# A change to a kernel

A Trainium2 kernel in raw Bass. Each change is traced through the code before it is run; then its result is given, and at the end why.

## The inputs

From the reference program:

~~~python
kernel_name = 'mk_conv_attn_hybrid_d2_conv_nchw128_r4_58730a'
~~~

The reference program's inputs, by name, type and shape:

~~~text
x: float32 [8, 32, 16, 16]
L0_conv_w_dw: float32 [16, 1, 5, 5]
L0_conv_ln_w: float32 [16]
L0_conv_w_off: float32 [3, 16]
L0_conv_wq: float32 [32, 32]
L0_conv_wk: float32 [32, 32]
L0_conv_wv: float32 [32, 32]
L0_conv_wo: float32 [32, 32]
L0_conv_rpe: float32 [4, 31, 31]
L1_ffn_gate_w: float32 [16, 32]
L1_ffn_gate_b: float32 [16]
L1_ffn_weight1: float32 [16, 33, 128]
L1_ffn_weight2: float32 [16, 129, 32]
~~~

## The kernel

This version passes the check below. Parts that the changes do not touch are left out, as marked.

~~~python
from contextlib import ExitStack
import numpy as np
import concourse.bass as bass
from concourse import mybir
F32 = mybir.dt.float32
BF16 = mybir.dt.bfloat16
U32 = mybir.dt.uint32
ALU = mybir.AluOpType
ACT = mybir.ActivationFunctionType
AX = mybir.AxisListType
P = 128
B, C = 8, 32
IMG = 16
M = IMG * IMG
NHALF = M // P
G = 2
GC = C // G
HG = 2
DH = C // (G * HG)
KS, STRIDE, PAD = 5, 4, 2
PADIMG = IMG + 2 * PAD
NK = IMG // STRIDE
N = NK * NK
RPE = 2 * IMG - 1
RPAD = RPE + 1
MAXSHIFT = 4
WIN = IMG + 1 + MAXSHIFT
NE, HID = 16, 128
E4 = P // C
EQ = NE // E4
TOPK = 8
NT = 2
B4 = B // NT
EPS = 1e-5
BUSY = {
    "xn_ready": 45, "off_ready": 22, "off_blk_ready": 28, "w_smp_ready": 6, "xs_ready": 8,
    "t1_ready": 2, "t1_second": 3, "g_low_ready": 4,
    "chosen_ready": 0, "pooled_ready": 10, "hidden_ready": 6, "out2_ready": 5,
}
QK_SCALE = float(DH) ** -0.5
OFFSET = 1.0 / NK * 0.5 * (IMG - 1)
SCORE_BOUND = float(C)
TAKEN = -3e38
SQRT_SET, LN_EXP_SET, GELU_SET = 3, 6, 10
SHUT = 2.0 ** 40
PX = P + B4
def columns(*widths):
    places, at = {}, 0
    for name, width in widths:
        places[name] = (at, at + width)
        at += width
    return places, at
CONST_COLS, NCONST = columns(
# ... lines 54 to 58 left out
CONST_CUTS = (0, CONST_COLS["ident"][0], CONST_COLS["same_b4"][0], CONST_COLS["shut"][0], NCONST)
WEIGHT_COLS, NWEIGHT = columns(
    ("wq", G * C), ("dw", KS * KS), ("ln_w", 1), ("w_off", 3), ("wkvo", 3 * G * C), ("rpe", G * HG * RPAD),
    ("gate_w", NE), ("gate_b", 1), ("bias1", NE), ("bias2", C))
WEIGHT_CUT = WEIGHT_COLS["wkvo"][0]
def table_columns():
    half = 0.5 * (IMG - 1)
    at = half * ((0.5 / IMG * 2 - 1) - ((np.arange(NK) + 0.5) / NK * 2 - 1)) + IMG - 1
    least = np.floor(at - OFFSET).astype(int)
    assert (np.floor(at + OFFSET) - least).max() <= MAXSHIFT
    return least.tolist(), at - least
def shape_constants():
    c = np.zeros((P, NCONST), np.float32)
    def put(name, a):
        lo, hi = CONST_COLS[name]
        c[:, lo:hi] = np.broadcast_to(np.asarray(a, np.float64).reshape(len(a), -1), (P, hi - lo))
# ... lines 75 to 87 left out
    ref_y, ref_x = np.repeat(ref, NK), np.tile(ref, NK)
# ... lines 89 to 102 left out
def build(nc, x_in, consts_in, weights_in, w1_in, w2_in, out):
    with ExitStack() as ctx:
        def sb(name, shape, dt=F32):
            return ctx.enter_context(nc.sbuf_tensor(name, shape, dt))
        def sem(name):
            return ctx.enter_context(nc.semaphore(name))
        ps = ctx.enter_context(nc.psum_tensor("ps", [P, 8 * 512], F32))
        def bank(n, cols=512):
            return ps[:, 512 * n:512 * n + cols]
# ... lines 112 to 116 left out
        def const(name):
            lo, hi = CONST_COLS[name]
            return cst[:, lo:hi]
        def weight(name):
            lo, hi = WEIGHT_COLS[name]
            return wts[:, lo:hi]
        ident, same_b = const("ident"), const("same_b")
        wq = weight("wq").rearrange("p (g o) -> p g o", g=G)
        wkvo = weight("wkvo").rearrange("p (w g o) -> p w g o", w=3, g=G)
        stats = sb("stats", [P, G, 6])
        meanvar = sb("meanvar", [P, G, 2])
        gn_std = sb("gn_std", [P, G])
        gn_rstd = sb("gn_rstd", [P, G])
# ... lines 130 to 132 left out
        wblk = sb("wblk", [P, 3, G, G, B, GC])
# ... lines 134 to 194 left out
        e_fold = sb("e_fold", [P, B4, M])
# ... lines 196 to 206 left out
        e_tok = sb("e_tok", [P, B, NHALF, M])
# ... lines 208 to 232 left out
        early_ot_ps = ps[:, 512 + M:1024]
        late_sums_ps = ps[:, 6 * 512:8 * 512].rearrange("p (q m) -> p q m", q=NHALF)[:, :, 0:P]
        late_ot_ps = [ps[:, 512 * n + M:512 * n + M + P] for n in (6, 0)]
# ... lines 236 to 245 left out
        voc_ps = [bank(4 + g, NT * PX).rearrange("p (t x) -> p t x", t=NT) for g in range(G)]
        u_ps = bank(2).rearrange("p (t h b c) -> p t h b c", t=NT, h=NHALF, b=B4)
        pickt_ps = [bank(n, P) for n in (5, 7)]
        recrow_ps = bank(6, P)[0:C]
        out2_ps = bank(7, C)
        pool_ps = bank(4, P)[0:C]
        cen_ps = bank(6, G * N)
        var_ps = bank(7, G * N)
        tx_ps = ps[:, 7 * 512 + 64:7 * 512 + 64 + G]
        lg_ps = ps[:, 3072:4096].rearrange("p (h g t k j) -> p h g t k j", h=NHALF, g=G, t=NT, k=HG)
        hid_ps = bank(3, P).rearrange("p (q e b) -> p q e b", q=EQ, e=E4)
        first_banks, second_banks = [(4, 5), (2, 3)], (6, 7)
        late_ps = ps[:, 1024:3072].rearrange("p (b h q) -> p b h q", b=B4, h=NHALF)
        def banks(pair, cols):
            return ps[:, 512 * pair[0]:512 * pair[0] + 1024].rearrange("p (b q) -> p b q", b=2)[:, :, 0:cols]
        x_loaded = [sem(f"x_loaded{g}") for g in range(G)]
        const_loaded = [sem(f"const_loaded{n}") for n in range(4)]
        weights_loaded = [sem(f"weights_loaded{n}") for n in range(2)]
        w1_loaded, w2_loaded = sem("w1_loaded"), sem("w2_loaded")
        stored = sem("stored")
        dve_step, pool_step = sem("dve_step"), sem("pool_step")
        gn_var_ready, gn_std_ready, xn_ready = sem("gn_var_ready"), sem("gn_std_ready"), sem("xn_ready")
        wq_ready, wkvo_ready, gate_blk_ready = sem("wq_ready"), sem("wkvo_ready"), sem("gate_blk_ready")
        back_to_n_ready = sem("back_to_n_ready")
        rpe_blk_ready, qpad_zeroed = sem("rpe_blk_ready"), sem("qpad_zeroed")
# ... lines 271 to 274 left out
        off_ready = sem("off_ready")
        centered, squared, var_done = sem("centered"), sem("squared"), sem("var_done")
        off_std_ready, off_n_ready = sem("off_std_ready"), sem("off_n_ready")
        off_blk_ready, off_done = sem("off_blk_ready"), sem("off_done")
# ... lines 279 to 281 left out
        w_smp_ready = sem("w_smp_ready")
        hat_rel_ready, masks_ready, taps_ready = sem("hat_rel_ready"), sem("masks_ready"), sem("taps_ready")
        sampled, xs_ready = sem("sampled"), sem("xs_ready")
# ... lines 285 to 302 left out
        scores_done, exp_ready = sem("scores_done"), sem("exp_ready")
        sums_done, sum_c_ready, ot_done, ut_ready = sem("sums_done"), sem("sum_c_ready"), sem("ot_done"), sem("ut_ready")
        folded_ready, u_sq_late_ready = sem("folded_ready"), sem("u_sq_late_ready")
# ... lines 306 to 317 left out
        def conv_view(g, i):
            rows = qpad_ps[g][:, STRIDE * i:STRIDE * i + KS, :]
            return bass.AP(tensor=rows.tensor, offset=rows.offset,
                           ap=[list(rows.ap[0]), [STRIDE, NK], [PADIMG, KS], [1, KS]])
        def hidden_diagonal():
            first = hidden_blk[:, :, 0, 0, :]
            return bass.AP(tensor=first.tensor, offset=first.offset,
                           ap=[list(first.ap[0]), [E4 * E4 * B, EQ], [E4 * B + B, E4], [1, B]])
        block = ctx.enter_context(nc.Block())
        def tap(engine, product, g, h, window, shift, weights, x0=0):
            return engine.tensor_tensor(
                product[:, g, :, 8 * h:8 * h + 8, x0:],
                window[:, 16 * h:16 * h + 16, x0 + shift:IMG + shift].rearrange("p (y h) x -> p h y x", h=HG),
                weights[:, g, x0:].unsqueeze(1).unsqueeze(1).to_broadcast([P, HG, 8, IMG - x0]), ALU.mult)
        def by_image(a):
            return a[:, :, 0:P].rearrange("p t (b c) -> p t b c", c=C)
        def centred_ps(h):
            return by_image(att_ps[h])
        def by_denominator(engine, h, t):
            def images(a):
                return a[:, h].rearrange("p (g t b) n -> p g t b n", g=G, t=NT)[:, :, t]
            sums = d_rec[:, h].rearrange("p (g t b) -> p g t b", g=G, t=NT)[:, :, t]
            return engine.tensor_tensor(images(d_prob), images(d_exp), sums.unsqueeze(3).to_broadcast([P, G, B, N]),
                                        ALU.mult)
        @block.sync
        def _(sp):
            def load_const(n):
                cols = slice(CONST_CUTS[n], CONST_CUTS[n + 1])
                sp.dma_start(cst[:, cols], consts_in[:, cols]).then_inc(const_loaded[n], 16)
            sp.dma_start(x_sb[:, 0, :], x_in[0]).then_inc(x_loaded[0], 16)
            load_const(0)
            load_const(1)
            sp.dma_start(wts[:, WEIGHT_CUT:], weights_in[:, WEIGHT_CUT:]).then_inc(weights_loaded[1], 16)
            load_const(2)
            load_const(3)
            sp.dma_start(w1_sb[:, :, :], w1_in).then_inc(w1_loaded, 16)
            for t in range(NT):
                for b in range(B4):
                    sp.dma_start(x_nat[C * b:C * b + C, t, :],
                                 x_in[:, GC * (B4 * t + b):GC * (B4 * t + b) + GC, :]).then_inc(x_nat_loaded, 16)
            sp.wait_ge(y_ready, 1)
            sp.dma_start(out[0], y_sb[:, 0, :]).then_inc(stored, 16)
            sp.wait_ge(stored, 32)
        @block.gpsimd
        def _(pool):
            steps = [0]
            def link(ins):
                steps[0] += 1
                ins.then_inc(pool_step, 1)
                pool.wait_ge(pool_step, steps[0])
            nc.gpsimd.memset(ln_sq[:, :, :, C:C + 1], EPS).then_inc(eps_set, 1)
            nc.gpsimd.memset(ones[:, :], 1.0).then_inc(ones_set, 1)
            nc.gpsimd.memset(left[:, :, :, :, 0:1], 0.0).then_inc(left_edge_zeroed, 1)
            nc.gpsimd.memset(pooled[:, :, :, :], 0.0).then_inc(pooled_zeroed, 1)
            nc.gpsimd.memset(hidden_blk[:, :, :, :, :], 0.0).then_inc(hidden_zeroed, 1)
            def blocks(dst, src, n_groups, width):
                return nc.gpsimd.tensor_tensor(
                    dst, src.unsqueeze(2).to_broadcast([P, n_groups, B, width]),
                    same_b.unsqueeze(1).unsqueeze(3).to_broadcast([P, n_groups, B, width]), ALU.mult)
            pool.wait_ge(weights_loaded[0], 16)
            pool.wait_ge(const_loaded[0], 16)
            blocks(wblk[:, 0, 1], wq[:, 1].rearrange("p (g o) -> p g o", g=G), G, GC).then_inc(wq_ready, 1)
            pool.wait_ge(weights_loaded[1], 16)
            pool.wait_ge(const_loaded[2], 16)
            same_b4 = const("same_b4").rearrange("p (t b) -> p t b", t=NT)
            rpe = weight("rpe").rearrange("p (g k) -> p g k", g=G)
            nc.gpsimd.tensor_tensor(
                rpe_blk[:, :, :, :], rpe.unsqueeze(2).to_broadcast([P, G, 4, HG * RPAD]),
                const("minus_b4").unsqueeze(1).unsqueeze(3).to_broadcast([P, G, 4, HG * RPAD]),
                ALU.mult).then_inc(rpe_blk_ready, 1)
            link(nc.gpsimd.tensor_scalar(wk_s[:, :, :], wkvo[:, 0], QK_SCALE, None, ALU.mult))
            for g in range(G):
                blocks(wblk[:, 1, g], wk_s[:, g].rearrange("p (g o) -> p g o", g=G), G, GC).then_inc(wkvo_ready, 1)
                blocks(wblk[:, 2, g], wkvo[:, 1, g].rearrange("p (g o) -> p g o", g=G), G, GC).then_inc(wkvo_ready, 1)
            pool.wait_ge(const_loaded[1], 16)
            nc.gpsimd.tensor_copy(back_to_n[:, :].rearrange("p (r x) -> p x r", x=NK),
                                  ident.rearrange("p (x r) -> p x r", x=NK)).then_inc(back_to_n_ready, 1)
            pool.wait_ge(off_n_ready, 1)
            nc.gpsimd.tensor_tensor(
                gate_blk[:, :, :, :], weight("gate_w").unsqueeze(1).unsqueeze(3).to_broadcast([P, NT, NE, B]),
                same_b4.unsqueeze(2).to_broadcast([P, NT, NE, B]), ALU.mult).then_inc(gate_blk_ready, 1)
            pool.wait_ge(wo_c_ready, 1)
            image = same_b.rearrange("p (t b) -> p t b", t=NT)
            for g in range(G):
                nc.gpsimd.tensor_tensor(
                    by_image(woblk_c[:, g]), wo_c[:, g].unsqueeze(1).unsqueeze(1).to_broadcast([P, NT, B4, C]),
                    image.unsqueeze(3).to_broadcast([P, NT, B4, C]), ALU.mult).then_inc(wkvo_ready, 1)
            pool.wait_ge(txh_ready, 1)
            link(nc.gpsimd.tensor_scalar(tx[:, :], txh[:, :], -OFFSET, const("ref_x"), ALU.mult, ALU.add))
            for g in range(G):
                last = nc.gpsimd.tensor_scalar(over[:, g, :], const("steps"), tx[:, g:g + 1], None, ALU.is_le)
            link(last)
            link(nc.gpsimd.tensor_tensor(odd_over[:, :], over[:, :, 0], over[:, :, 1], ALU.subtract))
            nc.gpsimd.tensor_tensor(odd[:, :], odd_over[:, :], over[:, :, 2], ALU.add).then_inc(masks_ready, 1)
            link(nc.gpsimd.tensor_tensor(pairs[:, :, :], over[:, :, 0::2], over[:, :, 1::2], ALU.add))
            link(nc.gpsimd.tensor_tensor(whole[:, :], pairs[:, :, 0], pairs[:, :, 1], ALU.add))
# ... lines 414 to 417 left out
            for h in range(NHALF):
                pool.wait_ge(hat_smp_ready, 2 + h)
                nc.gpsimd.tensor_tensor(w_smp[:, h], hat_smp[:, h], hat_smp[:, 2], ALU.mult).then_inc(w_smp_ready, 1)
            link(nc.gpsimd.tensor_scalar(tap_prev[:, :, :], dist[:, :, :], -1.0, 0.0, ALU.mult, ALU.max))
            link(nc.gpsimd.tensor_tensor(tap_both[:, :, :], tap_next[:, :, :], tap_prev[:, :, :], ALU.add))
            nc.gpsimd.tensor_scalar(tap_here[:, :, :], tap_both[:, :, :], -1.0, 1.0, ALU.mult,
                                    ALU.add).then_inc(taps_ready, 1)
            pool.wait_ge(win_copied, 1)
            pool.wait_ge(taps_ready, 1)
            for h in range(NHALF):
                tap(nc.gpsimd, left, 0, h, win, -1, tap_prev, 1).then_inc(part_ready[0], 1)
                tap(nc.gpsimd, right, 0, h, win, 1, tap_next).then_inc(part_ready[0], 1)
                tap(nc.gpsimd, here, 0, h, win, 0, tap_here).then_inc(part_ready[0], 1)
            for g in range(G):
                nc.gpsimd.tensor_scalar(woblk_c[:, g, :, P:PX], image, wo_sum[:, g:g + 1], 1.0 / C, ALU.mult,
                                        ALU.mult).then_inc(wkvo_ready, 1)
            pool.wait_ge(d_rec_ready, 1)
            for t in range(NT):
                by_denominator(nc.gpsimd, 0, t).then_inc(d_prob_ready[0], 1)
            for h in range(NHALF):
                pool.wait_ge(ln_c_ready, h + 1)
                nc.gpsimd.tensor_tensor(
                    by_image(x_tok[:, h]), by_image(ln_c[:, h]),
                    ln_c[:, h, :, P:PX].unsqueeze(3).to_broadcast([P, NT, B4, C]), ALU.add).then_inc(x_tok_ready, 1)
        @block.scalar
        def _(act):
            act.dma_start(x_sb[:, 1, :], x_in[1]).then_inc(x_loaded[1], 16)
            act.dma_start(wts[:, 0:WEIGHT_CUT], weights_in[:, 0:WEIGHT_CUT]).then_inc(weights_loaded[0], 16)
            def load_table(functions):
                nc.scalar.add_instruction(mybir.InstLoadActFuncSet(
                    name=nc.get_next_instruction_name(), act_func_set_id=functions, ins=[], outs=[]))
            load_table(SQRT_SET)
            act.dma_start(w2_sb[:, :, :], w2_in[:, 0:HID, :].rearrange("e h o -> h e o")).then_inc(w2_loaded, 16)
            act.wait_ge(const_loaded[0], 16)
            act.wait_ge(gn_var_ready, 1)
            nc.scalar.activation(gn_std[:, :], meanvar[:, :, 1], ACT.Sqrt, bias=const("eps")).then_inc(gn_std_ready, 1)
            def copy_q(g):
                act.wait_ge(off_ready, g + 1)
                nc.scalar.activation(q_sb[:, g].rearrange("p (y x) -> p y x", y=IMG), q_ps[g],
                                     ACT.Copy).then_inc(q_copied, 1)
            act.wait_ge(xn_turned, 1)
            nc.scalar.activation(xn_tok[:, :, :, :], xnt_ps, ACT.Copy, scale=0.5).then_inc(xn_tok_copied, 1)
            copy_q(0)
            act.wait_ge(centered, 1)
            nc.scalar.activation(off_sq[:, :], cen_ps, ACT.Square).then_inc(squared, 1)
            act.wait_ge(var_done, 1)
            nc.scalar.activation(off_std[:, :], var_ps, ACT.Sqrt, bias=const("eps")).then_inc(off_std_ready, 1)
            load_table(GELU_SET)
            act.wait_ge(off_n_ready, 1)
            nc.scalar.activation(off_blk[:, :, :, :], off_nblk[:, :, :, :], ACT.Gelu).then_inc(off_blk_ready, 1)
            copy_q(1)
            for j in range(2):
# ... lines 470 to 473 left out
            def distance(a, k, axis, place):
                act.wait_ge(points_ready, axis + 1)
                return nc.scalar.activation(a[:, k], points[:, axis], ACT.Abs, bias=const(place)[:, k:k + 1],
                                            scale=-1.0)
            for k in range(4):
                distance(a_rel, k, 0, "at_row").then_inc(a_rel_ready, 1)
            def hat(k, after):
                act.wait_ge(a_smp_ready, after)
                return nc.scalar.activation(hat_smp[:, k], a_smp[:, k], ACT.Relu, bias=1.0, scale=-1.0)
# ... lines 483 to 493 left out
            def copy_heads(w, ready):
                for hh in range(HG):
                    nc.scalar.activation(kv[:, w, :, :, hh], kv_ps[w].rearrange("p g (t j) -> p g t j", t=NT), ACT.Copy,
                                         scale=const("head")[:, hh:hh + 1]).then_inc(ready, 1)
            act.wait_ge(k_done, 1)
            copy_heads(0, k_ready)
# ... lines 500 to 511 left out
            def inverse_root(k, h):
                act.wait_ge(ln_ss_ready, NHALF * k + h + 1)
                nc.scalar.activation(ln_log[:, k, h], ln_ss[:, k, h], ACT.Ln,
                                     scale=1.0 / C if k else 1.0).then_inc(ln_log_ready, 1)
                act.wait_ge(ln_log_ready, NHALF * k + h + 1)
                nc.scalar.activation(ln_rstd[:, k, h], ln_log[:, k, h], ACT.Exp, scale=-0.5).then_inc(ln_rstd_ready, 1)
            def square_centred(h):
                act.wait_ge(att_done, h + 1)
                nc.scalar.activation(ln_sq[:, h, :, 0:C].rearrange("p (t b) c -> p t b c", t=NT), centred_ps(h), ACT.Square,
                                     scale=float(C) ** -0.5).then_inc(ln_sq_ready, 1)
            def keep_centred(h):
                nc.scalar.activation(ln_c[:, h], att_ps[h], ACT.Copy).then_inc(ln_c_ready, 1)
# ... lines 524 to 528 left out
            act.wait_ge(t1_turned, 1)
            nc.scalar.activation(t1_t[:, :, 0:P], t1t_ps, ACT.Copy).then_inc(t1_copied[0], 1)
            act.wait_ge(t1_ready, 1 + NT)
            keep_centred(1)
            def exponent(dst, scores):
                return nc.scalar.activation(dst, scores, ACT.Exp, bias=const("bound"))
            for h in range(NHALF):
                act.wait_ge(scores_done, h + 1)
                exponent(e_tok[:, 0:2, h], banks(first_banks[h], M)).then_inc(exp_ready, 1)
            act.wait_ge(scores_done, 3)
            exponent(e_tok[:, 2:4].rearrange("p b h q -> p b (h q)"), banks(second_banks, 512)).then_inc(exp_ready, 1)
            act.wait_ge(scores_done, 4)
            exponent(e_tok[:, B4:, 0], late_ps[:, :, 0]).then_inc(exp_ready, 1)
            for q in range(NHALF):
                queries = slice(P * q, P * q + P)
                exponent(e_tok[:, B4:, 1, queries], late_ps[:, :, 1, queries]).then_inc(exp_ready, 1)
            def square(dst, src, scale=1.0):
                return nc.scalar.activation(dst, src, ACT.Square, scale=scale)
            act.wait_ge(ut_ready, 1)
            square(sum_sq[:, 0], early_sum_ps, EPS ** 0.5).then_inc(sum_sq_ready, 1)
            square(u_sq[:, 0], ut[:, 0]).then_inc(u_sq_ready, 1)
            act.wait_ge(ut_ready, 2)
            square(u_sq[:, 1, 0:P], ut[:, 1, 0:P]).then_inc(u_sq_ready, 1)
            square(sum_sq[:, 1, 0:P], late_sums_ps[:, 0], EPS ** 0.5).then_inc(sum_sq_ready, 1)
            act.wait_ge(sum_c_ready, 3)
            square(sum_sq[:, 1, P:], late_sums_ps[:, 1], EPS ** 0.5).then_inc(sum_sq_ready, 1)
            for h in range(NHALF):
                inverse_root(1, h)
            nc.scalar.activation(sum_log[:, 0], early_sum_ps, ACT.Ln).then_inc(sum_log_ready, 1)
            nc.scalar.activation(sum_log[:, 1].rearrange("p (q m) -> p q m", q=NHALF), late_sums_ps, ACT.Ln).then_inc(
                sum_log_ready, 1)
            act.wait_ge(g_done, 2)
# ... lines 561 to 572 left out
            act.wait_ge(y_ready, 2)
            act.dma_start(out[1], y_sb[:, 1, :]).then_inc(stored, 16)
        @block.tensor
        def _(pe):
            mm = nc.tensor.matmul
            def nx_rows(nx):
                return slice(nx * P // NK, (nx + 1) * P // NK)
            def keep_busy(wait, n_bank):
                for _ in range(BUSY[wait]):
                    mm(bank(n_bank, P), zeros[:, :], zeros[:, :], start=True, stop=True)
            pe.wait_ge(zeros_set, 1)
            keep_busy("xn_ready", 7)
            pe.wait_ge(wq_ready, 2)
            pe.wait_ge(qpad_zeroed, 1)
            for g in range(G):
                for gi in range(G):
                    pe.wait_ge(xn_ready, gi + 1)
                    last = mm(q_ps[g], wblk[:, 0, gi, g].rearrange("p b o -> p (b o)"),
                              xn[:, gi].rearrange("p (y x) -> p y x", y=IMG), start=(gi == 0), stop=(gi == G - 1))
                last.then_inc(q_done, 1)
            pe.wait_ge(const_loaded[1], 16)
            for h in range(NHALF):
                for g in range(G):
                    last = nc.tensor.transpose(xnt_ps[:, h, g], xn[:, g, h * P:(h + 1) * P], ident)
            last.then_inc(xn_turned, 1)
            keep_busy("off_ready", 7)
            pe.wait_ge(off_ready, G)
            mm(cen_ps, const("center"), off[:, :], start=True, stop=True).then_inc(centered, 1)
            pe.wait_ge(squared, 1)
            mm(var_ps, const("avg"), off_sq[:, :], start=True, stop=True).then_inc(var_done, 1)
            pe.wait_ge(const_loaded[3], 16)
            mm(off_ps[2].rearrange("p (g b n) -> p g b n", g=G, b=B), const("shut"),
               same_b.unsqueeze(1).unsqueeze(3).to_broadcast([P, G, B, N]), start=True, stop=False)
            keep_busy("off_blk_ready", 5)
            pe.wait_ge(off_blk_ready, 1)
            pe.wait_ge(xn_tok_copied, 1)
            cols = off_blk[:, :, :, :].rearrange("p g b n -> p (g b n)")
            def offset(j, start=True):
                return mm(off_ps[j], weight("w_off")[:, j:j + 1].to_broadcast([P, P]), cols, start=start, stop=True)
# ... lines 612 to 617 left out
            last.then_inc(off_done, 1)
            offset(2, start=False).then_inc(off_done, 1)
            pe.wait_ge(rpe_blk_ready, 1)
            pe.wait_ge(q_copied, G)
# ... lines 622 to 632 left out
            for h in range(NHALF):
                pe.wait_ge(w_smp_ready, h + 1)
                for g in range(G):
                    last = mm(xs_ps[:, g], xn_tok[:, h, g], w_smp[:, h, g * P:(g + 1) * P],
# ... lines 637 to 641 left out
            def project(w):
                for g in range(G):
                    for gi in range(G):
                        last = mm(kv_ps[w][:, g], wblk[:, 1 + w, gi, g].rearrange("p b o -> p (b o)"), xs[:, gi],
                                  start=(gi == 0), stop=(gi == G - 1))
                return last
            def turn_on(part, g, h, start=False):
                for hh in range(HG):
                    last = mm(lg_ps[:, h, g, :, hh], part[:, g, hh, 8 * h:8 * h + 8].rearrange("p y x -> p (y x)"),
                              back_to_n[:, :].rearrange("p (t j) -> p t j", t=NT), start=(start and hh == 0),
                              stop=True, is_transpose=True, skip_group_check=True)
                return last
# ... lines 654 to 656 left out
            def by_keys(h):
                for g in range(G):
                    mm(lg_ps[:, h, g].rearrange("p t k j -> p (t k j)"), q_sb[:, g, h * P:(h + 1) * P],
                       kv[:, 0, g].rearrange("p t k j -> p (t k j)"), start=False, stop=False, skip_group_check=True)
# ... lines 661 to 695 left out
            def turn_prob(h, t):
                pe.wait_ge(d_prob_ready[h], t + 1)
                for g in range(G):
                    first = NT * B * g + B * t
                    last = nc.tensor.transpose(
                        pt_ps[h][t][:, g], d_prob[:, h, first:first + B].rearrange("p b n -> p (b n)"), ident)
                last.then_inc(prob_turned, 1)
            def gather(h, t):
                pe.wait_ge(prob_copied[h], t + 1)
                for g in range(G):
                    last = mm(att_ps[h][:, t], prob_t[:, h, g, t], vo_c[:, g, t], start=False, stop=(g == G - 1),
                              skip_group_check=True)
                return last
# ... lines 709 to 718 left out
            def turn_half(out, rows, h):
                for t in range(NT):
                    last = mm(out[:, t, h * P:(h + 1) * P], rows[:, h, t, 0:P], ident,
                              start=(h == 0 and t == 0), stop=True, is_transpose=True, skip_group_check=True)
                return last
            def turn_t1(out, h, t):
                return nc.tensor.transpose(out, t1_rows[:, h, P * t:P * t + P], ident)
# ... lines 726 to 733 left out
            for t in range(NT):
                pe.wait_ge(t1_ready, 2 + t)
                turn_t1(t1t_late_ps[t], 1, t).then_inc(t1_turned, 1)
            def score(scores, b, h, start=True):
                rows = slice(C * (b % B4), C * (b % B4) + C)
                return mm(scores, t1_t[rows, b // B4, h * P:(h + 1) * P], t1_t[rows, b // B4, :], start=start,
                          stop=True, skip_group_check=True)
            def score_first(h):
                for b in range(2):
                    last = score(bank(first_banks[h][b], M), b, h)
                return last
            def score_second(h):
                for b in range(2, 4):
                    last = score(bank(second_banks[b - 2])[:, M * h:M * h + M], b, h, start=(h == 0))
                return last
            def attend(out, b, h, queries, start, stop):
                return mm(out[C * (b % B4):C * (b % B4) + C], t1[:, h, b], e_tok[:, b, h, queries], start=start, stop=stop,
                          skip_group_check=True)
            def add_up(out, b, e, start, stop):
                return mm(out[C * (b % B4):C * (b % B4) + C], ones[:, :], e, start=start, stop=stop,
                          skip_group_check=True)
            def turn_squares(squares, t, h, start=False):
                return mm(sq_ps[h][:, P * t:P * t + P], squares[:, t, h * P:(h + 1) * P], ident, start=start, stop=True,
                          is_transpose=True, skip_group_check=True)
            def turn_back(t):
                for h in range(NHALF):
                    last = mm(bank(2)[:, M * t + h * P:M * t + (h + 1) * P], ut[:, t, h * P:(h + 1) * P], ident,
                              start=(t == 0 and h == 0), stop=True, is_transpose=True, skip_group_check=True)
                return last
            def raw_logits(t, h, start=False):
                return mm(raw_ps[:, h].rearrange("p e b -> p (e b)"), ut[:, t, h * P:(h + 1) * P],
                          gate_blk[:, t].rearrange("p e b -> p (e b)"), start=start, stop=(t == NT - 1),
                          skip_group_check=True)
            for h in range(NHALF):
                pe.wait_ge(t1_copied[h], 1)
            score_first(0).then_inc(scores_done, 1)
            score_second(0)
            pe.wait_ge(ln_c_ready, 2)
            score_first(1).then_inc(scores_done, 1)
            score_second(1).then_inc(scores_done, 1)
            turn_half(ct_ps, ln_c, 1).then_inc(c_turned, 1)
            pe.wait_ge(t1_copied[1], NT)
            for h in range(NHALF):
                pe.wait_ge(x_tok_ready, h + 1)
                last = turn_half(conv_ps, x_tok, h)
            last.then_inc(conv_done, 1)
            pe.wait_ge(ones_set, 1)
            pe.wait_ge(c_copied, NT)
            pe.wait_ge(exp_ready, NHALF)
            for h in range(NHALF):
                for b in range(B4, B):
                    last = score(late_ps[:, b - B4, h], b, h, start=(h == 0))
            last.then_inc(scores_done, 1)
            pe.wait_ge(exp_ready, NHALF + 1)
            for h in range(NHALF):
                for b in range(B4):
                    last = attend(early_ot_ps, b, h, slice(0, M), start=(h == 0), stop=(h == 1))
            last.then_inc(ot_done, 1)
            pe.wait_ge(folded_ready, 2)
            for b in range(B4):
                last = add_up(early_sum_ps, b, e_fold[:, b], start=False, stop=True)
            last.then_inc(sums_done, 1)
            pe.wait_ge(x_conv_ready, 1)
            pe.wait_ge(exp_ready, NHALF + 2)
            for q in range(NHALF):
                queries = slice(P * q, P * q + P)
                for b in range(B4, B):
                    add_up(late_sums_ps[:, q], b, e_tok[:, b, 0, queries], start=True, stop=False)
                for b in range(B4, B):
                    attend(late_ot_ps[q], b, 0, queries, start=(q == 1), stop=False)
            for q in range(NHALF):
                queries = slice(P * q, P * q + P)
                pe.wait_ge(exp_ready, NHALF + 2 + q + 1)
                for b in range(B4, B):
                    last = add_up(late_sums_ps[:, q], b, e_tok[:, b, 1, queries], start=False, stop=True)
                last.then_inc(sums_done, 1)
                for b in range(B4, B):
                    last = attend(late_ot_ps[q], b, 1, queries, start=False, stop=True)
                last.then_inc(ot_done, 1)
            pe.wait_ge(u_sq_ready, 1)
            for h in range(NHALF):
                turn_squares(sum_sq, 0, h, start=True)
                turn_squares(u_sq, 0, h)
            pe.wait_ge(gate_blk_ready, 1)
            raw_logits(0, 0, start=True)
            pe.wait_ge(sum_sq_ready, 2)
            turn_squares(sum_sq, 1, 0)
            turn_squares(u_sq, 1, 0).then_inc(sq_turned, 1)
            raw_logits(1, 0)
            pe.wait_ge(sum_sq_ready, 3)
            turn_squares(sum_sq, 1, 1)
# ... lines 825 to 828 left out
            raw_logits(1, 1).then_inc(raw_done, 1)
            def bias(n):
                mm(g_ps[n], ident, weight("gate_b").to_broadcast([P, M]), start=True, stop=False, skip_group_check=True)
            def turn_logits(n, h):
                pe.wait_ge(g_tok_ready, h + 1)
                return mm(g_ps[n][:, h * P:(h + 1) * P], g_tok[:, h].rearrange("p e b -> p (e b)"), ident, start=False,
                          stop=(h == NHALF - 1), is_transpose=True, skip_group_check=True)
# ... lines 836 to 884 left out
        def _(dve):
            steps = [0]
            def link(ins):
                steps[0] += 1
                ins.then_inc(dve_step, 1)
                dve.wait_ge(dve_step, steps[0])
            tt = nc.vector.tensor_tensor
            ts = nc.vector.tensor_scalar
            stt = nc.vector.scalar_tensor_tensor
            reduce = nc.vector.tensor_reduce
            nc.vector.memset(zeros[:, :], 0.0).then_inc(zeros_set, 1)
            nc.vector.memset(ps[:, 1024:2048], 0.0).then_inc(qpad_zeroed, 1)
            for g in range(G):
                dve.wait_ge(x_loaded[g], 16)
                link(nc.vector.bn_stats(stats[:, g], x_sb[:, g]))
                last = nc.vector.bn_aggr(meanvar[:, g], stats[:, g])
            last.then_inc(gn_var_ready, 1)
            dve.wait_ge(weights_loaded[0], 16)
            dve.wait_ge(const_loaded[0], 16)
            tt(wblk[:, 0, 0],
               wq[:, 0].rearrange("p (g o) -> p g o", g=G).unsqueeze(2).to_broadcast([P, G, B, GC]),
               same_b.unsqueeze(1).unsqueeze(3).to_broadcast([P, G, B, GC]), ALU.mult).then_inc(wq_ready, 1)
            dve.wait_ge(gn_std_ready, 1)
            link(nc.vector.reciprocal(gn_rstd[:, :], gn_std[:, :]))
            for g in range(G):
                ts(xn[:, g], x_sb[:, g], meanvar[:, g, 0:1], gn_rstd[:, g:g + 1], ALU.subtract,
                   ALU.mult).then_inc(xn_ready, 1)
            dw = weight("dw").rearrange("p (a b) -> p a b", a=KS).unsqueeze(1).to_broadcast([P, NK, KS, KS])
            for g in range(G):
                dve.wait_ge(q_done, g + 1)
                for i in range(NK):
                    last = tt(taps[:, g, i].rearrange("p j (a b) -> p j a b", a=KS), conv_view(g, i), dw, ALU.mult)
                link(last)
                reduce(off[:, g * N:(g + 1) * N], taps[:, g].rearrange("p i j k -> p (i j) k"), AX.X,
                       ALU.add).then_inc(off_ready, 1)
            dve.wait_ge(off_ready, G)
            link(ts(off_w[:, :, :].rearrange("p g n -> p (g n)"), off[:, :], weight("ln_w"), None, ALU.mult))
            tt(off_wblk[:, :, :, :], off_w[:, :, :].unsqueeze(2).to_broadcast([P, G, B, N]),
               same_b.unsqueeze(1).unsqueeze(3).to_broadcast([P, G, B, N]), ALU.mult)
            dve.wait_ge(off_std_ready, 1)
            link(nc.vector.reciprocal(off_rstd[:, :, :].rearrange("p g n -> p (g n)"), off_std[:, :]))
            tt(off_nblk[:, :, :, :], off_wblk[:, :, :, :], off_rstd[:, :, :].unsqueeze(2).to_broadcast([P, G, B, N]),
               ALU.mult).then_inc(off_n_ready, 1)
            dve.wait_ge(weights_loaded[1], 16)
            link(reduce(wo_sum[:, :], wkvo[:, 2], AX.X, ALU.add))
            stt(out=wo_c[:, :, :], in0=wo_sum[:, :].unsqueeze(2).to_broadcast([P, G, C]), scalar=-1.0 / C,
                in1=wkvo[:, 2], op0=ALU.mult, op1=ALU.add).then_inc(wo_c_ready, 1)
            for axis in range(2):
                dve.wait_ge(tanh_ready, axis + 1)
                stt(out=points[:, axis].rearrange("p (q n) -> p q n", n=N),
                    in0=th[:, axis].rearrange("p (q n) -> p q n", n=N), scalar=OFFSET,
                    in1=const("points")[:, axis * N:(axis + 1) * N].unsqueeze(1).to_broadcast([P, G * B, N]),
                    op0=ALU.mult, op1=ALU.add).then_inc(points_ready, 1)
            for k in range(4):
                dve.wait_ge(a_rel_ready, k + 1)
                ts(minus_hat_rel[:, k], a_rel[:, k], -1.0, 0.0, ALU.add, ALU.min).then_inc(hat_rel_ready, 1)
            def shifted(g, width, mask, by):
                return nc.vector.copy_predicated(
                    table_ps[g][:, :, 0:width], mask.bitcast(U32).unsqueeze(2).to_broadcast([P, IMG * HG, width]),
                    table_ps[g][:, :, by:by + width])
# ... lines 945 to 953 left out
            stt(out=xs[:, :, :].rearrange("p g n -> p (g n)"), in0=half_tanh[:, :], scalar=1.0,
                in1=xs_ps.rearrange("p g n -> p (g n)"), op0=ALU.add, op1=ALU.mult).then_inc(xs_ready, 1)
            link(shifted(1, IMG + 2, over[:, 1, 3:4], 1))
            shifted(1, IMG + 1, odd[:, 1:2], 1).then_inc(shifts_done, 1)
# ... lines 958 to 967 left out
            for h in range(NHALF):
                dve.wait_ge(neighbour_chosen, h + 1)
                tap(nc.vector, right, 1, h, row_ps[1], 0, tap_both).then_inc(part_ready[1], 1)
            lg_rows = [lg_ps[:, h].rearrange("p g t k (b n) -> p (g t k b) n", n=N) for h in range(NHALF)]
            for h in range(NHALF):
# ... lines 973 to 976 left out
            for h in range(NHALF):
                dve.wait_ge(d_exp_ready, h + 1)
                link(reduce(d_sum[:, h], d_exp[:, h], AX.X, ALU.add))
                if h == 0:
                    nc.vector.reciprocal(d_rec[:, h], d_sum[:, h]).then_inc(d_rec_ready, 1)
                else:
                    link(nc.vector.reciprocal(d_rec[:, h], d_sum[:, h]))
                    for t in range(NT):
                        by_denominator(nc.vector, h, t).then_inc(d_prob_ready[h], 1)
            for t in range(NT):
                dve.wait_ge(prob_turned, NT + t + 1)
                nc.vector.tensor_copy(prob_t[:, 1, :, t], pt_ps[1][t]).then_inc(prob_copied[1], 1)
            def by_token(a):
                return a.rearrange("p (t b) -> p t b", t=NT).unsqueeze(3).to_broadcast([P, NT, B4, C])
            dve.wait_ge(eps_set, 1)
            for h in range(NHALF):
                dve.wait_ge(ln_sq_ready, h + 1)
                reduce(ln_ss[:, 0, h], ln_sq[:, h], AX.X, ALU.add).then_inc(ln_ss_ready, 1)
            dve.wait_ge(ln_c_ready, 1)
            dve.wait_ge(ln_rstd_ready, 1)
# ... lines 997 to 999 left out
            for t in range(NT):
                images = slice(B4 * t, B4 * t + B4)
                tt(t1[:, 1, images], centred_ps(1)[:, t],
                   ln_rstd[:, 0, 1, images].unsqueeze(2).to_broadcast([P, B4, C]), ALU.mult).then_inc(t1_ready, 1)
            for t in range(NT):
                dve.wait_ge(t1_turned, 2 + t)
                nc.vector.tensor_copy(t1_t[:, t, P:], t1t_late_ps[t]).then_inc(t1_copied[1], 1)
            dve.wait_ge(c_turned, 1)
            for t in range(NT):
                nc.vector.tensor_copy(c_t[:, t], ct_ps[:, t]).then_inc(c_copied, 1)
            dve.wait_ge(conv_done, 1)
            nc.vector.tensor_copy(x_conv[:, :, :], conv_ps).then_inc(x_conv_ready, 1)
            for n in range(2):
                images = slice(2 * n, 2 * n + 2)
                dve.wait_ge(exp_ready, NHALF + n)
                tt(e_fold[:, images], e_tok[:, images, 0], e_tok[:, images, 1], ALU.add).then_inc(folded_ready, 1)
            dve.wait_ge(c_copied, NT)
            dve.wait_ge(sums_done, 1)
            link(tt(sum_c[:, 0], early_sum_ps, c_t[:, 0], ALU.mult))
            dve.wait_ge(ot_done, 1)
            tt(ut[:, 0], early_ot_ps, sum_c[:, 0], ALU.add).then_inc(ut_ready, 1)
            for q in range(NHALF):
                queries = slice(P * q, P * q + P)
                dve.wait_ge(sums_done, 2 + q)
                if q == 0:
                    dve.wait_ge(ot_done, 2)
                tt(sum_c[:, 1, queries], late_sums_ps[:, q], c_t[:, 1, queries], ALU.mult).then_inc(sum_c_ready, q + 1)
                dve.wait_ge(sum_c_ready, 1 + 2 * q)
                dve.wait_ge(ot_done, 2 + q)
                tt(ut[:, 1, queries], late_ot_ps[q], sum_c[:, 1, queries], ALU.add).then_inc(ut_ready, 1)
            dve.wait_ge(ut_ready, 3)
            tt(u_sq[:, 1, P:], ut[:, 1, P:], ut[:, 1, P:], ALU.mult).then_inc(u_sq_late_ready, 1)
            for h in range(NHALF):
                dve.wait_ge(sq_turned, h + 1)
                reduce(ln_ss[:, 1, h], sq_ps[h].rearrange("p (b c) -> p b c", b=B), AX.X, ALU.add).then_inc(ln_ss_ready, 1)
            dve.wait_ge(raw_done, 1)
            for h in range(NHALF):
# ... lines 1037 to 1041 left out
            ts(g_low[:, :], top[:, 0:1], -1.0, None, ALU.mult).then_inc(g_low_ready, 1)
            nc.vector.match_replace(rest[:, :], top[:, :], g_ps[0], TAKEN).then_inc(g_low_ready, 1)
            dve.wait_ge(g_low_ready, 2)
            dve.wait_ge(g_exp_ready, 1)
            for h in range(NHALF):
# ... lines 1047 to 1049 left out
                if h == 0:
                    nc.vector.reciprocal(g_rec[:, :], g_sum[:, :]).then_inc(g_rec_ready, 1)
            for h in range(NHALF):
                dve.wait_ge(picked_turned, h + 1)
                tt(picked_t[:, h].rearrange("p (e b) -> p e b", b=B), pickt_ps[h].rearrange("p (e b) -> p e b", b=B),
                   ln_rstd[:, 1, h].unsqueeze(1).to_broadcast([P, NE, B]), ALU.mult).then_inc(picked_copied, 1)
            dve.wait_ge(g_rec_ready, 1)
            dve.wait_ge(const_loaded[2], 16)
            ts(row_rec[:, :], const("row_b"), g_rec[:, 0:1], None, ALU.mult)
            dve.wait_ge(rec_spread, 1)
            link(nc.vector.tensor_copy(rec_row[:, :], recrow_ps))
            def divide(out, attended, sums_inverse):
                dve.wait_ge(sum_rec_ready, 1)
                return tt(out, attended, sums_inverse, ALU.mult).then_inc(o_t_ready, 1)
            divide(o_t[:, 0], early_ot_ps, sum_rec[:, 0])
            dve.wait_ge(pooled_zeroed, 1)
# ... lines 1066 to 1087 left out
def kernel(x, L0_conv_w_dw, L0_conv_ln_w, L0_conv_w_off, L0_conv_wq, L0_conv_wk, L0_conv_wv, L0_conv_wo, L0_conv_rpe,
# ... lines 1089 to 1093 left out
    def put(name, a):
        lo, hi = WEIGHT_COLS[name]
        a = np.asarray(a).reshape(len(a), -1)
        w[:, lo:hi] = np.tile(a, (P // len(a), 1))
# ... lines 1098 to 1119 left out
    args = [nc.dram_tensor(name, a.shape, mybir.dt.from_np(a.dtype), kind="ExternalInput").ap()
            for name, a in arrays.items()]
    y = nc.dram_tensor("y", (NT, P, M), F32, kind="ExternalOutput").ap()
# ... lines 1123 to 1126 left out
~~~

## The check

Each version is built for the chip and then run in the instruction-level simulator with its race detector on. The run must end, and the outputs must be finite and agree with the reference within bounds. A version can fail by a data race, a semaphore race, a deadlock, NaN or inf, wrong values, a read of memory that it has not written, or a refusal by the build. The simulator fills memory that was never written with NaN and refuses most reads of bytes that still belong to an earlier tile. The race detector takes semaphore waits and drains, with what follows from them, as order. Queue order serves between TensorE's matmuls and transposes, except in the row-tile case below; on another engine it does not order a compute instruction's write after an earlier compute instruction's read, whatever the distance. It also counts as data races, when nothing orders them, two engines on one PSUM bank and 32-partition quadrant, reads included; two matmuls from different row tiles of one tiling mode into one bank and quadrant; and two Pool instructions in which different Q7 cores both read or both write the same 16 partitions, the cores being counted from each operand's start partition. A wait on an engine's compute instruction covers its earlier compute instructions. Most reads of SBUF or PSUM bytes last written under another tensor's name are refused, padding included.

## Change 1, to the kernel above

~~~diff
--- before.py
+++ after.py
@@ -33,7 +33,7 @@
 B4 = B // NT
 EPS = 1e-5
 BUSY = {
-    "xn_ready": 45, "off_ready": 22, "off_blk_ready": 28, "w_smp_ready": 6, "xs_ready": 8,
+    "xn_ready": 36, "off_ready": 20, "off_blk_ready": 28, "w_smp_ready": 6, "xs_ready": 8,
     "t1_ready": 2, "t1_second": 3, "g_low_ready": 4,
     "chosen_ready": 0, "pooled_ready": 10, "hidden_ready": 6, "out2_ready": 5,
 }
@@ -255,7 +255,7 @@
         lg_ps = ps[:, 3072:4096].rearrange("p (h g t k j) -> p h g t k j", h=NHALF, g=G, t=NT, k=HG)
         hid_ps = bank(3, P).rearrange("p (q e b) -> p q e b", q=EQ, e=E4)
         first_banks, second_banks = [(4, 5), (2, 3)], (6, 7)
-        late_ps = ps[:, 1024:3072].rearrange("p (b h q) -> p b h q", b=B4, h=NHALF)
+        late_ps = [ps[:, 512 * a:512 * a + 1024].rearrange("p (b h q) -> p b h q", b=2, h=NHALF) for a, _ in first_banks]
         def banks(pair, cols):
             return ps[:, 512 * pair[0]:512 * pair[0] + 1024].rearrange("p (b q) -> p b q", b=2)[:, :, 0:cols]
         x_loaded = [sem(f"x_loaded{g}") for g in range(G)]
@@ -339,6 +339,9 @@
             sums = d_rec[:, h].rearrange("p (g t b) -> p g t b", g=G, t=NT)[:, :, t]
             return engine.tensor_tensor(images(d_prob), images(d_exp), sums.unsqueeze(3).to_broadcast([P, G, B, N]),
                                         ALU.mult)
+        def fold(engine, n):
+            images = slice(2 * n, 2 * n + 2)
+            return engine.tensor_tensor(e_fold[:, images], e_tok[:, images, 0], e_tok[:, images, 1], ALU.add)
         @block.sync
         def _(sp):
             def load_const(n):
@@ -376,7 +379,8 @@
                     same_b.unsqueeze(1).unsqueeze(3).to_broadcast([P, n_groups, B, width]), ALU.mult)
             pool.wait_ge(weights_loaded[0], 16)
             pool.wait_ge(const_loaded[0], 16)
-            blocks(wblk[:, 0, 1], wq[:, 1].rearrange("p (g o) -> p g o", g=G), G, GC).then_inc(wq_ready, 1)
+            for gi in range(G):
+                blocks(wblk[:, 0, gi], wq[:, gi].rearrange("p (g o) -> p g o", g=G), G, GC).then_inc(wq_ready, 1)
             pool.wait_ge(weights_loaded[1], 16)
             pool.wait_ge(const_loaded[2], 16)
             same_b4 = const("same_b4").rearrange("p (t b) -> p t b", t=NT)
@@ -439,6 +443,8 @@
                 nc.gpsimd.tensor_tensor(
                     by_image(x_tok[:, h]), by_image(ln_c[:, h]),
                     ln_c[:, h, :, P:PX].unsqueeze(3).to_broadcast([P, NT, B4, C]), ALU.add).then_inc(x_tok_ready, 1)
+            pool.wait_ge(exp_ready, NHALF)
+            fold(nc.gpsimd, 0).then_inc(folded_ready, 1)
         @block.scalar
         def _(act):
             act.dma_start(x_sb[:, 1, :], x_in[1]).then_inc(x_loaded[1], 16)
@@ -449,8 +455,10 @@
             load_table(SQRT_SET)
             act.dma_start(w2_sb[:, :, :], w2_in[:, 0:HID, :].rearrange("e h o -> h e o")).then_inc(w2_loaded, 16)
             act.wait_ge(const_loaded[0], 16)
-            act.wait_ge(gn_var_ready, 1)
-            nc.scalar.activation(gn_std[:, :], meanvar[:, :, 1], ACT.Sqrt, bias=const("eps")).then_inc(gn_std_ready, 1)
+            for g in range(G):
+                act.wait_ge(gn_var_ready, g + 1)
+                nc.scalar.activation(gn_std[:, g:g + 1], meanvar[:, g, 1:2], ACT.Sqrt, bias=const("eps")).then_inc(
+                    gn_std_ready, 1)
             def copy_q(g):
                 act.wait_ge(off_ready, g + 1)
                 nc.scalar.activation(q_sb[:, g].rearrange("p (y x) -> p y x", y=IMG), q_ps[g],
@@ -538,10 +546,11 @@
             act.wait_ge(scores_done, 3)
             exponent(e_tok[:, 2:4].rearrange("p b h q -> p b (h q)"), banks(second_banks, 512)).then_inc(exp_ready, 1)
             act.wait_ge(scores_done, 4)
-            exponent(e_tok[:, B4:, 0], late_ps[:, :, 0]).then_inc(exp_ready, 1)
+            exponent(e_tok[:, B4:B4 + 2], late_ps[0]).then_inc(exp_ready, 1)
+            act.wait_ge(scores_done, 5)
             for q in range(NHALF):
                 queries = slice(P * q, P * q + P)
-                exponent(e_tok[:, B4:, 1, queries], late_ps[:, :, 1, queries]).then_inc(exp_ready, 1)
+                exponent(e_tok[:, B4 + 2:, :, queries], late_ps[1][:, :, :, queries]).then_inc(exp_ready, 1)
             def square(dst, src, scale=1.0):
                 return nc.scalar.activation(dst, src, ACT.Square, scale=scale)
             act.wait_ge(ut_ready, 1)
@@ -582,10 +591,10 @@
                     mm(bank(n_bank, P), zeros[:, :], zeros[:, :], start=True, stop=True)
             pe.wait_ge(zeros_set, 1)
             keep_busy("xn_ready", 7)
-            pe.wait_ge(wq_ready, 2)
             pe.wait_ge(qpad_zeroed, 1)
             for g in range(G):
                 for gi in range(G):
+                    pe.wait_ge(wq_ready, gi + 1)
                     pe.wait_ge(xn_ready, gi + 1)
                     last = mm(q_ps[g], wblk[:, 0, gi, g].rearrange("p b o -> p (b o)"),
                               xn[:, gi].rearrange("p (y x) -> p y x", y=IMG), start=(gi == 0), stop=(gi == G - 1))
@@ -773,21 +782,25 @@
             score_second(1).then_inc(scores_done, 1)
             turn_half(ct_ps, ln_c, 1).then_inc(c_turned, 1)
             pe.wait_ge(t1_copied[1], NT)
+            def score_late(n):
+                pe.wait_ge(exp_ready, n + 1)
+                for h in range(NHALF):
+                    for b in range(2):
+                        last = score(late_ps[n][:, b, h], B4 + 2 * n + b, h, start=(h == 0))
+                return last
+            score_late(0).then_inc(scores_done, 1)
             for h in range(NHALF):
                 pe.wait_ge(x_tok_ready, h + 1)
                 last = turn_half(conv_ps, x_tok, h)
             last.then_inc(conv_done, 1)
+            score_late(1).then_inc(scores_done, 1)
             pe.wait_ge(ones_set, 1)
             pe.wait_ge(c_copied, NT)
-            pe.wait_ge(exp_ready, NHALF)
-            for h in range(NHALF):
-                for b in range(B4, B):
-                    last = score(late_ps[:, b - B4, h], b, h, start=(h == 0))
-            last.then_inc(scores_done, 1)
-            pe.wait_ge(exp_ready, NHALF + 1)
-            for h in range(NHALF):
-                for b in range(B4):
-                    last = attend(early_ot_ps, b, h, slice(0, M), start=(h == 0), stop=(h == 1))
+            for n in range(2):
+                pe.wait_ge(exp_ready, NHALF + n)
+                for h in range(NHALF):
+                    for b in range(2 * n, 2 * n + 2):
+                        last = attend(early_ot_ps, b, h, slice(0, M), start=(h == 0), stop=(h == 1))
             last.then_inc(ot_done, 1)
             pe.wait_ge(folded_ready, 2)
             for b in range(B4):
@@ -795,21 +808,23 @@
             last.then_inc(sums_done, 1)
             pe.wait_ge(x_conv_ready, 1)
             pe.wait_ge(exp_ready, NHALF + 2)
+            def add_up_late(n, q):
+                for h in range(NHALF):
+                    for b in range(B4 + 2 * n, B4 + 2 * n + 2):
+                        last = add_up(late_sums_ps[:, q], b, e_tok[:, b, h, P * q:P * q + P], start=(h == 0), stop=(h == 1))
+                return last
+            def attend_late(n, q):
+                for h in range(NHALF):
+                    for b in range(B4 + 2 * n, B4 + 2 * n + 2):
+                        last = attend(late_ot_ps[q], b, h, slice(P * q, P * q + P), start=(q == 1 and h == 0), stop=(h == 1))
+                return last
             for q in range(NHALF):
-                queries = slice(P * q, P * q + P)
-                for b in range(B4, B):
-                    add_up(late_sums_ps[:, q], b, e_tok[:, b, 0, queries], start=True, stop=False)
-                for b in range(B4, B):
-                    attend(late_ot_ps[q], b, 0, queries, start=(q == 1), stop=False)
+                add_up_late(0, q)
+                attend_late(0, q)
             for q in range(NHALF):
-                queries = slice(P * q, P * q + P)
                 pe.wait_ge(exp_ready, NHALF + 2 + q + 1)
-                for b in range(B4, B):
-                    last = add_up(late_sums_ps[:, q], b, e_tok[:, b, 1, queries], start=False, stop=True)
-                last.then_inc(sums_done, 1)
-                for b in range(B4, B):
-                    last = attend(late_ot_ps[q], b, 1, queries, start=False, stop=True)
-                last.then_inc(ot_done, 1)
+                add_up_late(1, q).then_inc(sums_done, 1)
+                attend_late(1, q).then_inc(ot_done, 1)
             pe.wait_ge(u_sq_ready, 1)
             for h in range(NHALF):
                 turn_squares(sum_sq, 0, h, start=True)
@@ -897,18 +912,14 @@
             for g in range(G):
                 dve.wait_ge(x_loaded[g], 16)
                 link(nc.vector.bn_stats(stats[:, g], x_sb[:, g]))
-                last = nc.vector.bn_aggr(meanvar[:, g], stats[:, g])
-            last.then_inc(gn_var_ready, 1)
-            dve.wait_ge(weights_loaded[0], 16)
-            dve.wait_ge(const_loaded[0], 16)
-            tt(wblk[:, 0, 0],
-               wq[:, 0].rearrange("p (g o) -> p g o", g=G).unsqueeze(2).to_broadcast([P, G, B, GC]),
-               same_b.unsqueeze(1).unsqueeze(3).to_broadcast([P, G, B, GC]), ALU.mult).then_inc(wq_ready, 1)
-            dve.wait_ge(gn_std_ready, 1)
-            link(nc.vector.reciprocal(gn_rstd[:, :], gn_std[:, :]))
-            for g in range(G):
+                nc.vector.bn_aggr(meanvar[:, g], stats[:, g]).then_inc(gn_var_ready, 1)
+            for g in range(G):
+                dve.wait_ge(gn_var_ready, g + 1)
+                dve.wait_ge(gn_std_ready, g + 1)
+                link(nc.vector.reciprocal(gn_rstd[:, g:g + 1], gn_std[:, g:g + 1]))
                 ts(xn[:, g], x_sb[:, g], meanvar[:, g, 0:1], gn_rstd[:, g:g + 1], ALU.subtract,
                    ALU.mult).then_inc(xn_ready, 1)
+            dve.wait_ge(weights_loaded[0], 16)
             dw = weight("dw").rearrange("p (a b) -> p a b", a=KS).unsqueeze(1).to_broadcast([P, NK, KS, KS])
             for g in range(G):
                 dve.wait_ge(q_done, g + 1)
@@ -1009,10 +1020,8 @@
                 nc.vector.tensor_copy(c_t[:, t], ct_ps[:, t]).then_inc(c_copied, 1)
             dve.wait_ge(conv_done, 1)
             nc.vector.tensor_copy(x_conv[:, :, :], conv_ps).then_inc(x_conv_ready, 1)
-            for n in range(2):
-                images = slice(2 * n, 2 * n + 2)
-                dve.wait_ge(exp_ready, NHALF + n)
-                tt(e_fold[:, images], e_tok[:, images, 0], e_tok[:, images, 1], ALU.add).then_inc(folded_ready, 1)
+            dve.wait_ge(exp_ready, NHALF + 1)
+            fold(nc.vector, 1).then_inc(folded_ready, 1)
             dve.wait_ge(c_copied, NT)
             dve.wait_ge(sums_done, 1)
             link(tt(sum_c[:, 0], early_sum_ps, c_t[:, 0], ALU.mult))
~~~

### Trace

1. The hunks, in order.
   - `BUSY`: two counts of dummy matmuls into bank 7 drop, 45 to 36 and 22 to 20.
   - `late_ps`: one view over banks 2-5 becomes a list. Entry 0 covers banks 4,5 and entry 1 covers banks 2,3.
   - `fold`: new helper over `e_fold`, `e_tok`.
   - Pool: builds both `wblk[:, 0, gi]`; `fold(nc.gpsimd, 0)` is added at its end.
   - ACT: `gn_std` is computed per column; late exponents are regrouped by image pair.
   - PE: `wq_ready` is waited on per `gi`; `score_late` runs in two parts; early attends go by pair; late sums and attends are regrouped.
   - DVE: `gn_var_ready` is raised per g, normalisation goes per g, the `wblk` build is gone, and only fold 1 stays.

2. BUSY. The loop `mm(bank(n_bank, P), zeros, zeros, start=True, stop=True)` only repeats fewer times behind the same waits. No semaphore counts depend on it.

3. Normalisation. DVE runs bn_stats 0 (linked), bn_aggr 0 with `gn_var_ready`=1, then the same for g=1, giving 2. ACT waits for 1, writes `gn_std[:, 0:1]` from `meanvar[:, 0, 1:2]` ([P,1] each), and raises `gn_std_ready` to 1; then 2 for column 1. DVE waits for `gn_var_ready` g+1 and `gn_std_ready` g+1, takes the reciprocal of one column under `link`, then `ts` reads `meanvar[:, g, 0:1]` and `gn_rstd[:, g:g + 1]`. Each same-engine read after write has a semaphore wait: the Trainium skill's Vector engine page says the pipeline drain alone does not make such a pointer-scalar read safe, and the link supplies what is needed. Each semaphore has one incrementing engine, so no count is ambiguous.

4. Waits removed with the DVE block: `weights_loaded[0]` and `const_loaded[0]`. The first returns before `dw`. Is `same_b`, read later in `off_wblk`, still ordered after its load? DVE waits for `gn_std_ready`, whose producer follows `act.wait_ge(const_loaded[0], 16)`; `q_done` also leads back through PE's `wq_ready` to Pool's wait on the same load. The order follows transitively.

5. `wblk`. Pool raises `wq_ready` to 1 for gi=0 and 2 for gi=1. PE at (g=0, gi=0) waits for 1, at gi=1 for 2, and both are already met at g=1. PE reads `wblk[:, 0, gi, g]`, so index gi matches what Pool wrote. All operands start at partition 0, so each Q7 core keeps to its own 16 partitions, and the two outputs are disjoint.

6. Late scores. `first_banks` = [(4,5),(2,3)]. With b=2, h=2, q=256, each bank holds one image's two halves. `score_late(0)` waits for `exp_ready` 1, the exponent that reads banks 4,5, then writes image 4 to bank 4 and image 5 to bank 5: h=0 with start, h=1 without. `score_late(1)` waits for 2, the exponent of banks 2,3, then writes images 6,7 there. Operands `t1_t[rows, 1, :]` are complete: `t1_copied[1]` NT is waited for just before, `t1_copied[0]` earlier.

7. Row tiles. Image 4 uses rows 0-31 in bank 4, where image 0 used the same row tile. Image 6 (rows 64-95) enters bank 2 after image 0 (rows 0-31), and image 7 (96-127) enters bank 3 after image 1 (32-63). Those pairs differ in row tile, but the exponent read lies between and `exp_ready` 2 is waited for. Within one call the two row tiles go to different banks.

8. Could `score_late(0)` now collide with DVE's copy out of `ct_ps`, as it precedes `wait_ge(c_copied, NT)`? The declaration of `ct_ps` is left out. The printed old sequence wrote `ct_ps` and `conv_ps` with no wait on the exponents reading banks 2,3,4,5,6,7, and it passed the bank check, so neither can lie there. The late scores therefore do not touch those banks. The `c_copied` wait still precedes `attend(early_ot_ps, ...)` in bank 1, and `x_conv_ready` still precedes bank 0. `t1t_late_ps` readers are finished by `t1_copied[1]`.

9. Exponents. `scores_done` runs 1, 2 (`score_first`), 3 (`score_second(1)`), 4 and 5 (late). ACT waits for 1,2,3,4,5 in that order. Call 4 writes `e_tok[:, 4:6]` from `late_ps[0]`, both [P,2,2,256]; calls 5 and 6 write `e_tok[:, 6:8, :, queries]`, [P,2,2,128]. `exp_ready` reaches 6. While call 4 reads banks 4,5, PE may write banks 2,3: different banks.

10. Folds. Pool waits for `exp_ready` 2; calls 1 and 2 wrote `e_tok[:, 0:2, 0]` and `[:, 0:2, 1]`. DVE waits for 3; call 3 wrote images 2:4. The `e_fold` halves are disjoint SBUF. Two engines increment `folded_ready`; can either alone meet the wait? Only `wait_ge(folded_ready, 2)` is printed, and 2 needs both.

11. Early attends. For n=0 images 0,1 need `exp_ready` 2, for n=1 images 2,3 need 3. Quadrants 0-3 of bank 1 each see start at h=0 and accumulation at h=1. `add_up(early_sum_ps, ..., start=False)` follows all four starts, as before.

12. Late sums. After `exp_ready` 4, `add_up_late(0, 0)` starts quadrants 0,1 of bank 6 and accumulates h=1. `attend_late(0, 0)` has start False; its columns 256-383 have clear bits, so h=0 overwrites and h=1 adds. q=1 starts bank 7 and bank 0. Then at `exp_ready` 5, `add_up_late(1, 0)` starts quadrants 2,3 of bank 6. Would that start disturb quadrants 0,1? The Trainium skill's PSUM page gives the cleared region as the bank times the quadrants written; outputs here are 32 partitions, so it does not. q=1 waits for 6, matching call 6's queries.

13. Readers. `sums_done` goes 1,2,3 and `ot_done` 1,2,3, as DVE expects. For q=0 DVE waits for `ot_done` 2 before reading bank 6, after PE's last write there; PE continues in banks 7 and 0. At q=1 `sums_done` 3 precedes bank 7 and `ot_done` 3 precedes bank 0.

14. Deadlock search. `score_late(1)` follows conv, which needs Pool's `x_tok_ready`; Pool raises that before its new wait on `exp_ready` 2, and that needs only `score_first`. DVE's fold needs `exp_ready` 3, which needs `scores_done` 3, issued before conv. No cycle appears.

15. Weighing. No fault was found. The riskiest new access is `score_late` writing banks 4,5 and then 2,3 early; `pe.wait_ge(exp_ready, n + 1)` closes it against the exponent reads. Residual doubt lies in omitted bank assignments and any unseen use of `late_ps`. The forecast is that the version will pass.

Verdict before the run: it passes the check (chance of passing: 88 in 100).

### Result

The version passed the check. It also gave the right result on a Trainium2 chip.

## Why change 1 passed

A near version failed with a data race:

~~~text
PsumBankConflict: PSUM bank conflict (core 0): PE WRITE(ps) and the earlier PE WRITE(ps) both use PSUM bank 4, partitions 0-31, and nothing orders them: the earlier instruction is PE instruction #234 and engine PE is only synchronized with PE instructions through #225. PSUM collision: two Tensor Engine matmuls from different row tiles (stationary operands at SBUF partitions 0 and 32, tiling mode 32x128) write the same PSUM bank quadrant (partitions 0-127 and 0-127) without ordering. The PE array runs different row tiles of one tiling mode concurrently; on trn2 this is NRT error 1004 (PSUM_COLLISION) at 4 or more fp32 columns per matmul and silently wrong sums at 1-2 columns.
[cut]
~~~

From that version to this one (the hunks that bear on the fault; 2 others are left out):

~~~diff
--- before.py
+++ after.py
@@ -256,5 +256,5 @@
         hid_ps = bank(3, P).rearrange("p (q e b) -> p q e b", q=EQ, e=E4)
         first_banks, second_banks = [(4, 5), (2, 3)], (6, 7)
-        late_ps = [ps[:, 512 * a:512 * a + 1024].rearrange("p (b q) -> p b q", b=B4) for a, _ in first_banks]
+        late_ps = [ps[:, 512 * a:512 * a + 1024].rearrange("p (b h q) -> p b h q", b=2, h=NHALF) for a, _ in first_banks]
         def banks(pair, cols):
             return ps[:, 512 * pair[0]:512 * pair[0] + 1024].rearrange("p (b q) -> p b q", b=2)[:, :, 0:cols]
@@ -783,8 +783,9 @@
             turn_half(ct_ps, ln_c, 1).then_inc(c_turned, 1)
             pe.wait_ge(t1_copied[1], NT)
-            def score_late(h):
-                pe.wait_ge(exp_ready, h + 1)
-                for b in range(B4, B):
-                    last = score(late_ps[h][:, b - B4], b, h, start=(b % 2 == 0))
+            def score_late(n):
+                pe.wait_ge(exp_ready, n + 1)
+                for h in range(NHALF):
+                    for b in range(2):
+                        last = score(late_ps[n][:, b, h], B4 + 2 * n + b, h, start=(h == 0))
                 return last
             score_late(0).then_inc(scores_done, 1)
~~~

The easiest place to break was `score_late`. `score` takes its stationary operand from `rows = slice(C * (b % B4), ...)`, so image 4 works at SBUF partitions 0-31 and image 5 at 32-63: two row tiles, each writing all 128 output partitions. Queue order does not separate row tiles.

The deciding rule is that two row tiles of one tiling mode must not write one PSUM bank and quadrant unordered. The check states it, the message repeats it, and the Trainium skill's PSUM page gives it for the chip (error 1004, or silently wrong sums at 1-2 columns).

Here `rearrange("p (b h q) -> p b h q", b=2, h=NHALF)` gives each image a whole 512-column bank holding its two halves. Image 4 fills bank 4 and image 5 bank 5; after `pe.wait_ge(exp_ready, n + 1)`, images 6 and 7 fill banks 2 and 3. Only one row tile enters each bank per call.

The near version used `rearrange("p (b q) -> p b q", b=B4)`, giving each image 256 columns, and looped `for b in range(B4, B)` over `late_ps[h][:, b - B4]`. Images 4 and 5 then shared bank 4 with no wait between. The message names bank 4 and stationary partitions 0 and 32, which matches that pair. The kernel before the change was protected by its four-bank view, one image per bank.

The trace in hindsight. The forecast was right. Step 7 decided it: "Within one call the two row tiles go to different banks" is exactly what the near version lacked, and the same step orders images 6 and 7 behind the exponents of images 0 and 1. Step 15 named the writes of `score_late` as the riskiest access but weighed them there only against the exponent reads, while the near failure was between two of those matmuls; step 7 had already closed that. Step 8 rested on left-out declarations of `ct_ps` and `conv_ps`, inferring their banks from the old unwaited writes. The pass settles, for the simulator, that doubt and the one about unseen uses of `late_ps`.

To carry over. When scores are repacked into PSUM so that fewer banks hold a group, list for each bank the start partitions of the stationary operands that write it; two row tiles of one tiling mode in one bank and quadrant need a wait or an explicit drain between them, since TensorE queue order does not serve there.
